# Attention pass: logits rotated over three PSUM banks, the turned row maxima moved to a shared bank, and a new issue order on the tensor engine

A Trainium2 kernel in raw Bass, reviewed for correctness before it was run.

## The reference

~~~python
import numpy as np
import jax
import jax.numpy as jnp
def _softmax(x, axis=-1):
    return jax.nn.softmax(x, axis=axis)
def _gelu(x):
    return jax.nn.gelu(x, approximate=True)
def _silu(x):
    return jax.nn.silu(x)
def _sigmoid(x):
    return jax.nn.sigmoid(x)
def _layernorm(x, axis=-1, eps=1e-05):
    m = jnp.mean(x, axis=axis, keepdims=True)
    v = jnp.var(x, axis=axis, keepdims=True)
    return (x - m) / jnp.sqrt(v + eps)
def _scatter_add(tgt, idx, src, axis=0):
    return tgt.at[idx].add(src)
def _segment_sum(src, seg, n):
    return jax.ops.segment_sum(src, seg, n)
kernel_name = 'mk_prb_d1_jaxref_r8_7519e2'
def setup_inputs(seed: int=0):
    np.random.seed(seed)
    _w = jnp.asarray
    def _L0_attn_setup():
        import jax, jax.numpy as jnp
        import numpy as np
        import math
        D_MODEL = 128
        N_HEADS = 16
        D_K = D_MODEL // N_HEADS
        BATCH = 4
        SEQ = 256
        TRAINING_PROGRESS = 0.25
        CONVERGENCE_PHASE = 0.5
        TENSION = abs(1.0 - 1.0)
        def _pos_encoding(seq_len, d, yellow):
            phase_mod = 0.1 * math.sin(2.0 * math.pi * TRAINING_PROGRESS)
            i_even = jnp.arange(0, d, 2, dtype=jnp.float32)
            denom = jnp.power(10000.0, 2.0 * i_even / d) * (1.0 + yellow * phase_mod)
            pos = jnp.arange(seq_len, dtype=jnp.float32)
            ang = pos[:, None] / denom[None, :]
            pe = jnp.zeros((seq_len, d), jnp.float32)
            pe = pe.at[:, 0::2].set(jnp.sin(ang))
            pe = pe.at[:, 1::2].set(jnp.cos(ang))
            return pe
        key = jax.random.key(seed)
        ks = jax.random.split(key, 8)
        x = jax.random.normal(ks[0], (BATCH, SEQ, D_MODEL), dtype=jnp.float32)
        rby = jax.random.uniform(ks[1], (3,), dtype=jnp.float32)
        s = 0.02
        Wq = jax.random.normal(ks[2], (D_MODEL, D_MODEL), dtype=jnp.float32) * s
        Wk = jax.random.normal(ks[3], (D_MODEL, D_MODEL), dtype=jnp.float32) * s
        Wv = jax.random.normal(ks[4], (D_MODEL, D_MODEL), dtype=jnp.float32) * s
        Wo = jax.random.normal(ks[5], (D_MODEL, D_MODEL), dtype=jnp.float32) * s
        bq = jnp.zeros((D_MODEL,), jnp.float32)
        bk = jnp.zeros((D_MODEL,), jnp.float32)
        bv = jnp.zeros((D_MODEL,), jnp.float32)
        bo = jnp.zeros((D_MODEL,), jnp.float32)
        ln_gamma = jnp.ones((D_MODEL,), jnp.float32)
        ln_beta = jnp.zeros((D_MODEL,), jnp.float32)
        return {'x': x, 'rby': rby, 'Wq': Wq, 'bq': bq, 'Wk': Wk, 'bk': bk, 'Wv': Wv, 'bv': bv, 'Wo': Wo, 'bo': bo, 'ln_gamma': ln_gamma, 'ln_beta': ln_beta}
    _L0_attn_in = _L0_attn_setup()
    def _L0_ffn_setup():
        import jax, jax.numpy as jnp
        import numpy as np
        HIDDEN = 128
        FFN = 4 * HIDDEN
        NUM_EXPERTS = 8
        TOP_K = 2
        B, S = (4, 256)
        key = jax.random.key(seed)
        ks = jax.random.split(key, 7)
        scale = 0.02
        return {'x': jax.random.normal(ks[0], (B, S, HIDDEN), dtype=jnp.float32), 'gate_w': jax.random.normal(ks[1], (HIDDEN, NUM_EXPERTS), dtype=jnp.float32) * scale, 'gate_b': jnp.zeros((NUM_EXPERTS,), dtype=jnp.float32), 'w1': jax.random.normal(ks[2], (NUM_EXPERTS, HIDDEN, FFN), dtype=jnp.float32) * scale, 'b1': jnp.zeros((NUM_EXPERTS, FFN), dtype=jnp.float32), 'w2': jax.random.normal(ks[3], (NUM_EXPERTS, FFN, HIDDEN), dtype=jnp.float32) * scale, 'b2': jnp.zeros((NUM_EXPERTS, HIDDEN), dtype=jnp.float32)}
    _L0_ffn_in = _L0_ffn_setup()
    _d = {'L0_attn_x': _L0_attn_in['x'], 'L0_attn_rby': _L0_attn_in['rby'], 'L0_attn_Wq': _L0_attn_in['Wq'], 'L0_attn_bq': _L0_attn_in['bq'], 'L0_attn_Wk': _L0_attn_in['Wk'], 'L0_attn_bk': _L0_attn_in['bk'], 'L0_attn_Wv': _L0_attn_in['Wv'], 'L0_attn_bv': _L0_attn_in['bv'], 'L0_attn_Wo': _L0_attn_in['Wo'], 'L0_attn_bo': _L0_attn_in['bo'], 'L0_attn_ln_gamma': _L0_attn_in['ln_gamma'], 'L0_attn_ln_beta': _L0_attn_in['ln_beta'], 'L0_ffn_gate_w': _L0_ffn_in['gate_w'], 'L0_ffn_gate_b': _L0_ffn_in['gate_b'], 'L0_ffn_w1': _L0_ffn_in['w1'], 'L0_ffn_b1': _L0_ffn_in['b1'], 'L0_ffn_w2': _L0_ffn_in['w2'], 'L0_ffn_b2': _L0_ffn_in['b2']}
    _x0 = _d['L0_attn_x']
    _d['L0_attn_x'] = jax.random.normal(jax.random.fold_in(jax.random.key(seed), 1), (4, 1024, 128), dtype=_x0.dtype)
    del _x0
    return _d
def reference(L0_attn_x, L0_attn_rby, L0_attn_Wq, L0_attn_bq, L0_attn_Wk, L0_attn_bk, L0_attn_Wv, L0_attn_bv, L0_attn_Wo, L0_attn_bo, L0_attn_ln_gamma, L0_attn_ln_beta, L0_ffn_gate_w, L0_ffn_gate_b, L0_ffn_w1, L0_ffn_b1, L0_ffn_w2, L0_ffn_b2):
    def _L0_attn_ref(x, rby, Wq, bq, Wk, bk, Wv, bv, Wo, bo, ln_gamma, ln_beta):
        import jax, jax.numpy as jnp
        import numpy as np
        import math
        D_MODEL = 128
        N_HEADS = 16
        D_K = D_MODEL // N_HEADS
        BATCH = 4
        SEQ = 256
        TRAINING_PROGRESS = 0.25
        CONVERGENCE_PHASE = 0.5
        TENSION = abs(1.0 - 1.0)
        def _pos_encoding(seq_len, d, yellow):
            phase_mod = 0.1 * math.sin(2.0 * math.pi * TRAINING_PROGRESS)
            i_even = jnp.arange(0, d, 2, dtype=jnp.float32)
            denom = jnp.power(10000.0, 2.0 * i_even / d) * (1.0 + yellow * phase_mod)
            pos = jnp.arange(seq_len, dtype=jnp.float32)
            ang = pos[:, None] / denom[None, :]
            pe = jnp.zeros((seq_len, d), jnp.float32)
            pe = pe.at[:, 0::2].set(jnp.sin(ang))
            pe = pe.at[:, 1::2].set(jnp.cos(ang))
            return pe
        B, S, d = x.shape
        red, blue, yellow = (rby[0], rby[1], rby[2])
        x = x + _pos_encoding(S, d, yellow)[None, :, :]
        def proj(W, b):
            return (x @ W.T + b).reshape(B, S, N_HEADS, D_K).transpose(0, 2, 1, 3)
        Q, K, V = (proj(Wq, bq), proj(Wk, bk), proj(Wv, bv))
        scale = jnp.sqrt(D_K * (1.0 + TENSION * red))
        logits = jnp.einsum('bhqd,bhkd->bhqk', Q, K) / scale
        scale_matrix = 1.0 + red * 0.1 + blue * 0.05 + yellow * 0.15
        logits = logits * scale_matrix
        attn = jax.nn.softmax(logits, axis=-1)
        eps_adaptive = 0.1 * math.sin(2.0 * math.pi * CONVERGENCE_PHASE)
        out = jnp.einsum('bhqk,bhkd->bhqd', attn, V) * (1.0 + yellow * eps_adaptive)
        out = out.transpose(0, 2, 1, 3).reshape(B, S, d)
        out = out @ Wo.T + bo
        x = x + out
        mean = jnp.mean(x, axis=-1, keepdims=True)
        var = jnp.var(x, axis=-1, keepdims=True)
        eps_rby = 1e-05 * (1.0 + blue * 0.1)
        gamma_rby = ln_gamma * (1.0 + red * 0.1 + yellow * 0.05)
        normalized = (x - mean) / jnp.sqrt(var + eps_rby)
        return normalized * gamma_rby + ln_beta
    def _L0_ffn_ref(x, gate_w, gate_b, w1, b1, w2, b2):
        import jax, jax.numpy as jnp
        import numpy as np
        HIDDEN = 128
        FFN = 4 * HIDDEN
        NUM_EXPERTS = 8
        TOP_K = 2
        B, S = (4, 256)
        b, s, h = x.shape
        xt = x.reshape(b * s, h)
        probs = jax.nn.softmax(xt @ gate_w + gate_b, axis=-1)
        _, idx = jax.lax.top_k(probs, TOP_K)
        one_hot = jax.nn.one_hot(idx, NUM_EXPERTS, dtype=xt.dtype)
        mask = (one_hot.sum(axis=1) > 0).astype(xt.dtype)
        h1 = jax.nn.relu(jnp.einsum('th,ehf->etf', xt, w1) + b1[:, None, :])
        out_e = jnp.einsum('etf,efh->eth', h1, w2) + b2[:, None, :]
        out = jnp.einsum('eth,te->th', out_e, mask)
        return out.reshape(b, s, h)
    x = L0_attn_x
    xn = _layernorm(x, axis=-1)
    x = x + _L0_attn_ref(xn, L0_attn_rby, L0_attn_Wq, L0_attn_bq, L0_attn_Wk, L0_attn_bk, L0_attn_Wv, L0_attn_bv, L0_attn_Wo, L0_attn_bo, L0_attn_ln_gamma, L0_attn_ln_beta) + _L0_ffn_ref(xn, L0_ffn_gate_w, L0_ffn_gate_b, L0_ffn_w1, L0_ffn_b1, L0_ffn_w2, L0_ffn_b2)
    return x
_drawn_inputs = setup_inputs
def setup_inputs(seed=0):
    import zlib
    import numpy as np
    out = dict(_drawn_inputs(seed))
    spreads = {'L0_attn_bq': (0.0, 0.8),
     'L0_attn_bk': (0.0, 0.8),
     'L0_attn_bv': (0.0, 0.787),
     'L0_attn_bo': (0.0, 0.1),
     'L0_attn_ln_gamma': (1.0, 0.2),
     'L0_attn_ln_beta': (0.0, 0.1),
     'L0_ffn_gate_b': (0.0, 0.1),
     'L0_ffn_b1': (0.0, 0.371),
     'L0_ffn_b2': (0.0, 0.1)}
    factors = {'L0_attn_Wq': 8.0, 'L0_attn_Wk': 8.0, 'L0_attn_Wv': 4.215, 'L0_attn_Wo': 3.356}
    for name, (base, spread) in spreads.items():
        noise = np.random.default_rng([zlib.crc32(name.encode()), seed]).standard_normal(out[name].shape)
        drawn = base * np.exp(spread * noise) if base else spread * noise
        out[name] = jnp.asarray(drawn.astype(out[name].dtype))
    for name, factor in factors.items():
        out[name] = (out[name] * factor).astype(out[name].dtype)
    return out
~~~

## The kernel before

This version passed the check below.

Parts that the change does not touch are left out, as marked.

~~~python
from contextlib import ExitStack
import concourse.bass as bass
from concourse import mybir
F32 = mybir.dt.float32
BF16 = mybir.dt.bfloat16
F32R = mybir.dt.float32r
ALU = mybir.AluOpType
ACT = mybir.ActivationFunctionType
AX_X = mybir.AxisListType.X
P = 128
B, S, D = 4, 1024, 128
H, DK = 16, 8
NT = S // P
E, F = 8, 512
FT = F // P
CH = 512
NC = S // CH
U = 4
NG = H // U
NU = B * NG
NW = NU * NC
PARTS = 3
PROD = PARTS * PARTS * DK
KR = 96
KR2 = KR + PARTS
RING = 4
HALF = 2 * S
ITEMS = 16
LEAD = 3
PI = 3.14159265358979
PI_DOWN = 3.1415925
TILES = E * FT
CHUNKS = B * NC
LAG = 2
PARTS_STORES = PARTS * NG * 16
TAIL_STEPS = 16
ORDER = "I01P23TI"
TENSION = abs(1.0 - 1.0)
PHASE = 0.1
EPS_ADAPTIVE = 0.1 * 1.2246467991473532e-16
ROUND = 1.5 * 2.0 ** 23
TWO_PI_HI = 6.28125
TWO_PI_LO = 6.283185307179586 - 6.28125
class Chain:
    def __init__(self, eng, sem):
        self.eng, self.sem, self.n, self.base, self.outer = eng, sem, 0, 0, []
    def done(self, ins):
        ins.then_inc(self.sem, 1)
        self.n += 1
    def settle(self):
        self.eng.wait_ge(self.sem, self.base + self.n)
    def link(self, ins):
        self.done(ins)
        self.settle()
    def turn(self, i, per_turn):
        self.outer.append((self.base, self.n, per_turn))
        self.base = self.base + i * per_turn
    def end_turns(self, turns):
        self.base, start, per_turn = self.outer.pop()
        assert self.n - start == per_turn, (self.n - start, per_turn)
        self.n = start + turns * per_turn
def row(vec, n=P):
    return vec.partition_broadcast(n)
def build(nc, x, rby, wqT, bq, wkT, bk, wvT, bv, woT, bo, gamma, beta, gate_w, gate_b, w1, b1T, w2, b2T,
          ident_in, freq, pos, rank_in, out):
    with ExitStack() as whole:
        def sb(ctx, name, shape, dt=F32):
            return ctx.enter_context(nc.sbuf_tensor(name, shape, dt))
        def sem(name):
            return whole.enter_context(nc.semaphore(name))
        qk_parts = nc.dram_tensor("qk_parts", (2, NU, PARTS, DK, U, S), BF16, kind="Internal").ap()
        mask_rows = nc.dram_tensor("mask_rows", (B, E, S), BF16, kind="Internal").ap()
        xp_rows = nc.dram_tensor("xp_rows", (B, S, D), F32, kind="Internal").ap()
        attn_sums = nc.dram_tensor("attn_sums", (2, B, P, S), F32, kind="Internal").ap()
        bank = whole.enter_context(nc.psum_tensor("bank", [P, 8, CH], F32))
        X = sb(whole, "X", [P, B * NT, D])
        V = sb(whole, "V", [P, B * NT, D])
        ident = sb(whole, "ident", [P, P])
        wo = sb(whole, "wo", [P, D])
        bo_row = sb(whole, "bo_row", [P, D])
# ... lines 81 to 147 left out
        item_ready = sem("item_ready")
        item_read = sem("item_read")
        max_ready = sem("max_ready")
        max_turned = sem("max_turned")
        maxT_ready = sem("maxT_ready")
        maxT_parts = sem("maxT_parts")
        max_in = sem("max_in")
# ... lines 155 to 175 left out
        def two_banks(i):
            return bank[:, i:i + 2, :].rearrange("p c s -> p (c s)")
        with ExitStack() as experts:
            W1H = sb(experts, "W1H", [P, E, F], F32R)
# ... lines 180 to 184 left out
            XTH = sb(experts, "XTH", [P, B * S], F32R)
            XTL = sb(experts, "XTL", [P, B * S], F32R)
            with ExitStack() as one:
# ... lines 188 to 220 left out
                with nc.Block() as block:
# ... lines 222 to 261 left out
                    def _(act):
# ... lines 263 to 274 left out
                        def front(b, first=False):
# ... lines 276 to 278 left out
                            act.wait_ge(xn_turned, b + 1)
                            nc.scalar.copy(xnT[:], two_banks(0)).then_inc(xnT_ready, 1)
                            nc.scalar.copy(XTH[:, bass.ds(b * S, S)], two_banks(0)).then_inc(xnT_ready, 1)
                            act.wait_ge(xp_turned, b + 1)
                            nc.scalar.copy(xpT[:], two_banks(2)).then_inc(xpT_ready, 1)
                            act.wait_ge(prob_in, b + 1)
                            nc.scalar.activation(gate[:, 2], gate[:, 1], ACT.Exp).then_inc(prob_exp, 1)
# ... lines 286 to 301 left out
                            act.wait_ge(q_rest, b + 1)
                            nc.scalar.copy(parts[:, 0, 1, :], q32[:]).then_inc(q_second, 1)
                            act.wait_ge(k_rest, b + 1)
                            nc.scalar.copy(parts[:, 1, 1, :], k32[:]).then_inc(k_second, 1)
                            if not first:
                                act.wait_ge(mask_stored, b * 16)
                            act.wait_ge(mask_turned, b + 1)
                            nc.scalar.copy(maskT[:], bank[0:E, 6:8, :].rearrange("p c s -> p (c s)")).then_inc(maskT_ready, 1)
                            if not first:
                                act.wait_ge(low_ready, 2 * b)
                            act.wait_ge(experts_in, b * (3 * 16) + 3 * 16)
                            pair = bass.ds(b * (E // B), E // B)
                            nc.scalar.copy(W1H[:, pair, :], raw[:, 0]).then_inc(high_ready, 1)
                            nc.scalar.copy(W2H[:, pair, :], raw[:, 1]).then_inc(high_ready, 1)
                        front(0, first=True)
                        with act.Fori(1, B) as b:
                            front(b)
                    @block.vector
                    def _(dve):
# ... lines 321 to 349 left out
                        ch.link(v.tensor_scalar(QSCALE, QSCALE, TMP, None, ALU.mult))
                        v.tensor_scalar(bqk[:, 0:1], bqk[:, 0:1], QSCALE, None, ALU.mult).then_inc(q_scaled, 1)
                        for b in range(B):
                            dve.wait_ge(x_in[b], 16)
# ... lines 354 to 358 left out
                        ch.settle()
                        v.tensor_scalar(var, mean_var[:, :, 1], 1e-5, None, ALU.add).then_inc(var_ready, 1)
                        dve.wait_ge(sine_ready, 2)
                        ch.link(v.tensor_tensor(half_sin[:], half_sin[:], half_sin[:], ALU.mult))
# ... lines 363 to 379 left out
                        GATE_STEPS = 16
# ... lines 381 to 449 left out
                    def _(pe):
                        mm, turned = nc.tensor.matmul, nc.tensor.transpose
                        pe.wait_ge(weights_in, 5 * 16)
                        def front(b, first=False):
# ... lines 454 to 462 left out
                            for t in range(NT):
                                last = turned(bank[:, 2 + t // 4, (t % 4) * P:(t % 4 + 1) * P], xs[:, t, :], ident[:])
                            last.then_inc(xp_turned, 1)
                            if not first:
                                pe.wait_ge(maskT_ready, b)
                            pe.wait_ge(xnT_ready, 2 * b + 2)
                            for t in range(NT):
                                last = mm(bank[:, 7, t * E:(t + 1) * E], xnT[:, t * P:(t + 1) * P], gw[:], start=True, stop=True)
                            last.then_inc(gate_ready, 1)
                            pe.wait_ge(xpT_ready, b + 1)
                            for c in range(NC):
                                last = mm(bank[:, 4 + c, :], wq[:], xpT[:, c * CH:(c + 1) * CH], start=True, stop=True)
                            last.then_inc(q_ready, 1)
                            for c in range(NC):
                                last = mm(bank[:, c, :], wk[:], xpT[:, c * CH:(c + 1) * CH], start=True, stop=True)
                            last.then_inc(k_ready, 1)
                            for t in range(NT):
                                last = mm(bank[:, 2 + t // 4, (t % 4) * P:(t % 4 + 1) * P], xpT[:, t * P:(t + 1) * P], wv[:],
                                          start=True, stop=True)
                            last.then_inc(v_ready, 1)
                            pe.wait_ge(mask_ready, b + 1)
                            for t in range(NT):
                                last = turned(bank[0:E, 6 + t // 4, (t % 4) * P:(t % 4 + 1) * P], mask[:, t, :], ident[:])
                            last.then_inc(mask_turned, 1)
                        front(0, first=True)
                        with pe.Fori(1, B) as b:
                            front(b)
            HIDDEN = (0, 1, 6, 7)
            CREDIT_SPLIT, CREDIT_USED, CREDIT_RELU, CREDIT_SUM, CREDIT_BASE = 2, 4, 8, 2, 1
            with ExitStack() as one:
                mask_all = sb(one, "mask_all", [P, 2, E, CH], BF16)
                hid = sb(one, "hid", [P, 2, CH])
                HH = sb(one, "HH", [P, FT, CH], F32R)
                HL = sb(one, "HL", [P, FT, CH], F32R)
                masked = sb(one, "masked", [P, 2, CH])
                acc = sb(one, "acc", [P, CH])
                with nc.Block() as block:
                    @block.sync
                    def _(sp):
                        def load_mask(c):
                            b, half = c >> 1, c & 1
                            if not isinstance(c, int):
                                b = b & (B - 1)
                                sp.compute_val(b)
# ... lines 507 to 509 left out
                            elif c:
                                sp.wait_ge(mask_spread, c * 16)
                            sp.dma_start(mask_all[:, bass.ds(half, 1)].rearrange("p o e s -> p (o e) s"),
                                         mask_rows[bass.ds(b, 1), :, bass.ds(half * CH, CH)].rearrange(
                                             "o e s -> (o e) s").partition_broadcast(P)).then_inc(mask_spread, 16)
                        load_mask(0)
# ... lines 516 to 520 left out
                    def _(act):
                        with act.Fori(0, CHUNKS) as c:
                            for j in range(TILES):
# ... lines 524 to 526 left out
                                act.wait_ge(hid_used, n - 3 + CREDIT_USED)
                                nc.scalar.activation(hid[:, j % 2, :], bank[:, HIDDEN[t], :], ACT.Relu,
                                                     bias=B1[:, e, t:t + 1]).then_inc(hid_relu, 1)
                                nc.scalar.activation(HH[:, t, :], bank[:, HIDDEN[t], :], ACT.Relu,
                                                     bias=B1[:, e, t:t + 1]).then_inc(hid_relu, 1)
                    @block.vector
                    def _(dve):
# ... lines 534 to 544 left out
                        def take(c, e, first=False):
                            n = c * E + e
                            dve.wait_ge(hid_used, n * FT + FT + CREDIT_USED)
                            if e == 0:
                                dve.wait_ge(mask_spread, c * 16 + 16)
                                if not first:
                                    dve.wait_ge(acc_turned, c)
                            dst = acc[:] if e == 0 else masked[:, e % 2, :]
                            v.scalar_tensor_tensor(dst, bank[:, 2 + e % 2, :], B2[:, e:e + 1],
                                                   mask_all[:, bass.ds(c & 1, 1), e, :].rearrange("p o s -> p (o s)"),
                                                   ALU.add, ALU.mult).then_inc(sum_read, 1)
                        def add(c, e):
# ... lines 557 to 560 left out
                        def give(c):
                            dve.wait_ge(acc_turned, c + 1)
                            xt = X[:, bass.ds(c * (NT // NC), NT // NC), :]
                            v.tensor_tensor(xt, xt, bank[:, 5, :].rearrange("p (t d) -> p t d", d=D),
                                            ALU.add).then_inc(base_ready, 1)
                        def chunk(c, first=False):
                            for j in range(TILES):
                                e = j // FT
                                split(c, j)
                                if j % FT == 2 and e:
                                    take(c, e - 1, first)
                                if j % FT == 3 and e > 1:
                                    add(c, e - 1)
                                if not first and j == 2:
                                    take(c - 1, E - 1)
                                if not first and j == 3:
                                    add(c - 1, E - 1)
                                if not first and j == 7:
                                    give(c - 1)
                        dve.wait_ge(beta_added, B)
# ... lines 581 to 587 left out
                    def _(pool):
                        for b in range(B):
                            xt = X[:, b * NT:(b + 1) * NT, :]
                            nc.gpsimd.tensor_tensor(xt, xt, beta_row[:].unsqueeze(1).to_broadcast([P, NT, D]),
                                                    ALU.add).then_inc(beta_added, 1)
                    @block.tensor
                    def _(pe):
                        mm, turned = nc.tensor.matmul, nc.tensor.transpose
                        def first_weights(c, j):
                            e, t, n = j // FT, j % FT, c * TILES + j
                            pe.wait_ge(hid_relu, 2 * (n - 3) + CREDIT_RELU)
                            dst, cols, at = bank[:, HIDDEN[t], :], slice(t * P, (t + 1) * P), bass.ds(c * CH, CH)
                            mm(dst, W1H[:, e, cols], XTH[:, at], start=True, stop=False)
                            mm(dst, W1H[:, e, cols], XTL[:, at], start=False, stop=False)
                            mm(dst, W1L[:, e, cols], XTH[:, at], start=False, stop=True).then_inc(hid_ready, 1)
                        def second_weights(c, j):
                            e, t = j // FT, j % FT
                            if t == 0:
                                pe.wait_ge(sum_read, c * E + e - 1 + CREDIT_SUM)
                            pe.wait_ge(hid_split, c * TILES + j + 1 + CREDIT_SPLIT)
                            dst, cols = bank[:, 2 + e % 2, :], slice(t * P, (t + 1) * P)
                            mm(dst, W2H[:, e, cols], HH[:, t, :], start=(t == 0), stop=False)
                            mm(dst, W2H[:, e, cols], HL[:, t, :], start=False, stop=False)
                            last = mm(dst, W2L[:, e, cols], HH[:, t, :], start=False, stop=(t == FT - 1))
                            last.then_inc(hid_used, 1)
                        def turn(c):
                            pe.wait_ge(acc_ready, c * (E - 1) + E - 1)
                            pe.wait_ge(base_ready, c + CREDIT_BASE)
                            for t in range(NT // NC):
                                last = turned(bank[:, 5, t * P:(t + 1) * P], acc[:, t * P:(t + 1) * P], ident[:])
                            last.then_inc(acc_turned, 1)
                        def chunk(c, first=False):
                            for j in range(TILES):
                                first_weights(c, j)
                                if j >= LAG:
                                    second_weights(c, j - LAG)
                                elif not first:
                                    second_weights(c - 1, TILES + j - LAG)
                                if j == 5 and not first:
                                    turn(c - 1)
                        chunk(0, first=True)
                        with pe.Fori(1, CHUNKS) as c:
                            chunk(c)
                        second_weights(CHUNKS - 1, TILES - 2)
                        second_weights(CHUNKS - 1, TILES - 1)
                        turn(CHUNKS - 1)
        STEPS = NT
        WIDE = (4, 5, 0, 1)
        CREDIT_AV, CREDIT_EXP, CREDIT_ITEM, CREDIT_PAIR, CREDIT_TURNED = STEPS, 2, 2, 1, 1
        CREDIT_MAX, CREDIT_SUMS = PARTS * 16, 2 * U * 16
        UC = U * S
        LOADS = 2 * PARTS
        CREDIT_UNIT = LOADS * 16
        with ExitStack() as two:
            QS = sb(two, "QS", [KR2, RING * UC], BF16)
            KS = sb(two, "KS", [KR2, RING * UC], BF16)
            probs = sb(two, "probs", [P, 2, U, CH])
            VS = sb(two, "VS", [P, STEPS, U, 32])
            row_max = sb(two, "row_max", [P, ITEMS])
            neg_max = sb(two, "neg_max", [P, ITEMS])
            maxT = sb(two, "maxT", [ITEMS, P])
            zeros = sb(two, "zeros", [ITEMS, P])
            max_rest = sb(two, "max_rest", [ITEMS, P])
            max_parts = sb(two, "max_parts", [ITEMS, PARTS, P], BF16)
            sums = sb(two, "sums", [P, 2, CH])
            blank = sb(two, "blank", [KR - PROD, S], BF16)
            one_row = sb(two, "one_row", [PARTS, S], BF16)
            with nc.Block() as block:
                @block.sync
                def _(sp):
                    def ahead(*values):
                        for value in values:
                            if not isinstance(value, int):
                                sp.compute_val(value)
                    def load_unit(u):
                        slot = u & (RING - 1)
                        ahead(slot)
                        cols = bass.ds(slot * UC, UC)
                        sp.wait_ge(unit_in, u * (LOADS * 16) + CREDIT_UNIT)
                        for i in range(PARTS):
                            rows = slice(i * PARTS * DK, (i + 1) * PARTS * DK)
                            sp.dma_start(KS[rows, cols], qk_parts[1, bass.ds(u, 1)].rearrange(
                                "o n d u s -> (o n d) (u s)")).then_inc(unit_in, 16)
                            q = qk_parts[0, bass.ds(u, 1), i].rearrange("o d u s -> (o d) (u s)")
                            sp.dma_start(QS[rows, cols], q.unsqueeze(0).to_broadcast([PARTS, DK, UC])).then_inc(unit_in, 16)
                    def load_max(v):
# ... lines 674 to 677 left out
                        for n in range(PARTS):
                            sp.dma_start(QS[KR + n:KR + n + 1, bass.ds(slot * HALF, HALF)],
                                         max_parts[:, n, :]).then_inc(max_in, 16)
                    def store_sums(w):
                        b, g, c = (w >> 3) & (B - 1), (w >> 1) & (NG - 1), w & (NC - 1)
                        ahead(b, g, c)
                        sp.wait_ge(sums_out, w + 1 + CREDIT_PAIR)
                        sp.wait_ge(sums_stored, w * (U * 16) + CREDIT_SUMS)
                        for u in range(U):
                            dst = attn_sums[:, bass.ds(b, 1), bass.ds(g * (U * DK) + u * DK, DK), bass.ds(c * CH, CH)]
                            sp.dma_start(dst.rearrange("m o d q -> (m o) d q"),
                                         sums[32 * u:32 * u + 2 * DK, bass.ds(c, 1), :]).then_inc(sums_stored, 16)
                    with sp.Fori(0, RING) as u:
                        load_unit(u)
                    with sp.Fori(0, LEAD) as v:
                        load_max(v)
                    load_max(LEAD)
                    with sp.Fori(0, NU - RING) as u:
                        store_sums(2 * u)
                        load_max(2 * u + (LEAD + 1))
                        store_sums(2 * u + 1)
                        ahead((u + RING) & (RING - 1))
                        sp.wait_ge(av_done, u * (NC * STEPS) + (NC * STEPS + CREDIT_AV))
                        load_unit(u + RING)
                        load_max(2 * u + (LEAD + 2))
                    with sp.Fori(2 * (NU - RING), NW - LEAD - 1) as w:
                        store_sums(w)
                        load_max(w + (LEAD + 1))
                    with sp.Fori(NW - LEAD - 1, NW) as w:
                        store_sums(w)
                    sp.wait_ge(sums_stored, NW * (U * 16) + CREDIT_SUMS)
                @block.tensor
                def _(pe):
                    mm = nc.tensor.matmul
                    def max_item(i, v):
                        if i == 0:
                            pe.wait_ge(unit_in, (v >> 1) * (LOADS * 16) + (LOADS * 16 + CREDIT_UNIT))
                        pe.wait_ge(item_read, v * ITEMS + (i - 1 + CREDIT_ITEM))
                        head, tile = i // NT, i % NT
                        at = (v & 7) * HALF + head * S
                        for c in range(NC):
                            last = mm(bank[:, 2 * (i % 2) + c, :], QS[0:KR, bass.ds(at + tile * P, P)],
                                      KS[0:KR, bass.ds(at + c * CH, CH)], start=True, stop=True)
                        last.then_inc(item_ready, 1)
                    def turn_max(v):
                        pe.wait_ge(max_ready, v + 1)
                        pe.wait_ge(maxT_ready, v + CREDIT_TURNED)
                        nc.tensor.transpose(bank[0:ITEMS, 7, 0:P], neg_max[:], ident[:]).then_inc(max_turned, 1)
                    def logits(w, t, u, wide=False, after_narrow=False):
                        if t == 0 and u == 0:
                            pe.wait_ge(max_in, (w >> 1) * (2 * PARTS * 16) + (2 * PARTS * 16 + CREDIT_MAX))
                        back = U if wide and not (after_narrow and t == 0) else 2
                        pe.wait_ge(exp_out, w * (STEPS * U) + (t * U + u + 1 - back + CREDIT_EXP))
                        at = ((w >> 1) & (RING - 1)) * UC + u * S
                        mm(bank[:, WIDE[u] if wide else 4 + u % 2, :], KS[:, bass.ds(at + t * P, P)],
                           QS[:, bass.ds(at + (w & 1) * CH, CH)], start=True, stop=True).then_inc(logits_ready, 1)
                    def product(w, t):
                        if t == 0:
                            pe.wait_ge(sums_out, w + CREDIT_PAIR)
                        pe.wait_ge(v_staged, (w >> 1) * STEPS + (t + 1))
                        pe.wait_ge(exp_out, w * (STEPS * U) + (t * U + U + CREDIT_EXP))
                        for u in range(U):
                            last = mm(bank[32 * u:32 * u + 32, 6, :], VS[:, t, u, :], probs[:, t % 2, u, :],
                                      start=(t == 0), stop=(t == STEPS - 1))
                        last.then_inc(av_done, 1)
                    def pair(w, items=True, turn=True, before=True):
                        wide = dict(wide=not items, after_narrow=turn)
                        if not items and turn:
                            pe.wait_ge(item_read, NW * ITEMS + CREDIT_ITEM)
                        for t in range(STEPS):
                            k = 0
                            for what in (ORDER if items else "01P2T3"):
                                if what in "0123":
                                    logits(w, t, int(what), **wide)
                                elif what == "I":
                                    max_item(2 * t + k, w + LEAD)
                                    k += 1
                                elif what == "P" and t:
                                    product(w, t - 1)
                                elif what == "P" and before:
                                    product(w - 1, STEPS - 1)
                                elif what == "T" and turn and t == 1:
                                    turn_max(w + (LEAD - 1))
                            if "T" not in ORDER and turn and t == 2:
                                turn_max(w + (LEAD - 1))
                    pe.wait_ge(pads_first, 2 * 16)
                    for i in range(ITEMS):
                        max_item(i, 0)
                    pe.wait_ge(pads_rest, 3 * 16)
                    with pe.Fori(1, LEAD) as v:
                        for i in range(ITEMS):
                            max_item(i, v)
                            if i == 3:
                                turn_max(v - 1)
                    pair(0, before=False)
                    with pe.Fori(1, NW - LEAD) as w:
                        pair(w)
                    pair(NW - LEAD, items=False)
                    with pe.Fori(NW - LEAD + 1, NW) as w:
                        pair(w, items=False, turn=False)
                    product(NW - 1, STEPS - 1)
                @block.scalar
                def _(act):
                    def pad(dst, src, signal):
                        rows, times = src.shape[0], dst.shape[1] // S
                        act.dma_start(dst.rearrange("p (n s) -> p n s", s=S),
                                      src[:].unsqueeze(1).to_broadcast([rows, times, S])).then_inc(signal, 16)
                    act.wait_ge(blank_ready, 2)
                    for operand in (KS, QS):
                        pad(operand[PROD:KR, 0:UC], blank, pads_first)
                    for operand in (KS, QS):
                        pad(operand[PROD:KR, UC:RING * UC], blank, pads_rest)
                    pad(KS[KR:KR2, :], one_row, pads_rest)
                    def take_turned(v):
                        act.wait_ge(max_turned, v + 1)
                        act.wait_ge(maxT_parts, v + 1)
                        nc.scalar.copy(maxT[:], bank[0:ITEMS, 7, 0:P]).then_inc(maxT_ready, 1)
                    def take_sums(w):
                        act.wait_ge(av_done, w * STEPS + (STEPS + CREDIT_AV))
                        act.wait_ge(sums_stored, w * (U * 16) + CREDIT_SUMS - U * 16)
                        nc.scalar.copy(sums[:, bass.ds(w & 1, 1), :].rearrange("p o q -> p (o q)"),
                                       bank[:, 6, :]).then_inc(sums_out, 1)
                    def exponentials(w, wide=False, turn=True, before=True):
                        for t in range(STEPS):
                            act.wait_ge(av_done, w * STEPS + (t - 1 + CREDIT_AV))
                            for u in range(U):
                                act.wait_ge(logits_ready, w * (STEPS * U) + (t * U + u + 1))
                                nc.scalar.activation(probs[:, t % 2, u, :], bank[:, WIDE[u] if wide else 4 + u % 2, :],
                                                     ACT.Exp).then_inc(exp_out, 1)
                                if before and t == 0 and u == 1:
                                    take_sums(w - 1)
                                if turn and t == 2 and u == 1:
                                    take_turned(w + (LEAD - 1))
                    for v in range(LEAD - 1):
                        take_turned(v)
                    exponentials(0, before=False)
                    with act.Fori(1, NW - LEAD) as w:
                        exponentials(w)
                    exponentials(NW - LEAD, wide=True)
                    with act.Fori(NW - LEAD + 1, NW) as w:
                        exponentials(w, wide=True, turn=False)
                    take_sums(NW - 1)
                @block.vector
                def _(dve):
                    v_ = nc.vector
                    v_.memset(blank[:], 0.0).then_inc(blank_ready, 1)
                    v_.memset(one_row[:], 1.0).then_inc(blank_ready, 1)
                    v_.memset(row_max[:, 0:1], 0.0).then_inc(item_read, CREDIT_ITEM)
                    v_.memset(row_max[:, 1:2], 0.0).then_inc(exp_out, CREDIT_EXP)
                    v_.memset(row_max[:, 2:3], 0.0).then_inc(av_done, CREDIT_AV)
                    v_.memset(row_max[:, 3:4], 0.0).then_inc(sums_stored, CREDIT_SUMS)
                    v_.memset(row_max[:, 4:5], 0.0).then_inc(max_in, CREDIT_MAX)
                    v_.memset(row_max[:, 7:8], 0.0).then_inc(unit_in, CREDIT_UNIT)
                    v_.memset(row_max[:, 5:6], 0.0).then_inc(sums_out, CREDIT_PAIR)
                    v_.memset(row_max[:, 6:7], 0.0).then_inc(maxT_parts, 1)
                    v_.memset(row_max[:, 8:9], 0.0).then_inc(maxT_ready, CREDIT_TURNED)
                    def reduce_item(i, v):
                        dve.wait_ge(item_ready, v * ITEMS + (i + 1))
                        v_.tensor_reduce(row_max[:, i:i + 1], two_banks(2 * (i % 2)), AX_X,
                                         ALU.max).then_inc(item_read, 1)
                    def negate(v):
                        dve.wait_ge(item_read, v * ITEMS + (ITEMS + CREDIT_ITEM))
                        v_.tensor_scalar(neg_max[:], row_max[:], -1.0, None, ALU.mult).then_inc(max_ready, 1)
                        dve.wait_ge(max_ready, v + 1)
                    with dve.Fori(0, NW) as v:
                        for i in range(ITEMS):
                            reduce_item(i, v)
                        negate(v)
                @block.gpsimd
                def _(pool):
                    ch = Chain(pool, pool_chain)
                    def stage_v(u, t):
                        pool.wait_ge(av_done, u * (NC * STEPS) + (t + 1))
                        pool.wait_ge(ones_set, 1)
                        at = bass.ds(((u >> 2) & (B - 1)) * NT + t, 1)
                        nc.gpsimd.tensor_copy(VS[:, t, :, 0:DK],
                                              V[:, at, bass.ds((u & (NG - 1)) * (U * DK), U * DK)].rearrange(
                                                  "p o (u d) -> p (o u) d", d=DK)).then_inc(v_staged, 1)
                    def split_max(v):
                        pool.wait_ge(maxT_ready, v + 1 + CREDIT_TURNED)
                        pool.wait_ge(max_in, v * (PARTS * 16) + CREDIT_MAX)
                        pool.wait_ge(ones_set, 1)
                        ch.link(nc.gpsimd.tensor_tensor(max_parts[:, 0, :], maxT[:], zeros[:], ALU.add))
                        ch.link(nc.gpsimd.tensor_tensor(max_rest[:], maxT[:], max_parts[:, 0, :], ALU.subtract))
                        ch.link(nc.gpsimd.tensor_tensor(max_parts[:, 1, :], max_rest[:], zeros[:], ALU.add))
                        nc.gpsimd.tensor_tensor(max_parts[:, 2, :], max_rest[:], max_parts[:, 1, :],
# ... lines 864 to 870 left out
                    with pool.Fori(0, NU - 1) as u:
                        ch.turn(u, 2 * 3)
                        split_max(2 * u + 2)
                        stage_v(u + 1, 0)
# ... lines 875 to 879 left out
        with ExitStack() as three:
            numer = sb(three, "numer", [P, B, S])
            denom = sb(three, "denom", [P, B, S])
            XP = sb(three, "XP", [P, B * NT, D])
# ... lines 884 to 889 left out
            with nc.Block() as block:
# ... lines 891 to 903 left out
                def _(act):
                    for b in range(B):
# ... lines 906 to 911 left out
                        last.then_inc(row_norm, NT)
                @block.tensor
                def _(pe):
                    for b in range(B):
# ... lines 916 to 918 left out
                        for t in range(NT):
                            last = nc.tensor.matmul(bank[:, 2 * (b % 2) + t // 4, (t % 4) * P:(t % 4 + 1) * P],
                                                    outT[:, b % 2, t * P:(t + 1) * P], wo[:], start=True, stop=True)
                        last.then_inc(proj_ready, 1)
                @block.vector
                def _(dve):
# ... lines 925 to 933 left out
                    def statistics(b):
# ... lines 935 to 947 left out
                        ch.settle()
                        v.tensor_scalar(v8[:, h], mean_var2[:, :, 1], LN_EPS, None, ALU.add).then_inc(row_var, 1)
                    def scale_rows(b):
                        h = b % 2
# ... lines 952 to 954 left out
                        ch.link(v.tensor_tensor(r8[:, h], r8[:, h], s8[:, h], ALU.add))
                        ch.link(v.tensor_scalar(r8[:, h], r8[:, h], 0.5, None, ALU.mult))
                        ch.link(v.reciprocal(r8[:, h], r8[:, h]))
                        v.scalar_tensor_tensor(shift[:, h], mean_var2[:, :, 0], -1.0, r8[:, h], ALU.mult,
# ... lines 959 to 990 left out
def kernel(**inputs):
# ... lines 992 to 1013 left out
    for name, a in laid.items():
        arrays[f"in_{name}"] = np.ascontiguousarray(a)
        args.append(nc.dram_tensor(f"in_{name}", arrays[f"in_{name}"].shape, mybir.dt.from_np(a.dtype),
                                   kind="ExternalInput").ap())
    out = nc.dram_tensor("out_0", (B, S, D), F32, kind="ExternalOutput").ap()
# ... lines 1019 to 1021 left out
~~~

## The change

The attention pass gives the narrow logits a third PSUM bank, so that the tensor engine can run further ahead of the exponentials. Bank 7 is freed for this by putting the transposed row maxima into bank 2, which the odd max items also use, with waits on `item_read` before the transpose and on `maxT_ready` before the next odd item. The step order becomes `"01P2T3II"`, so the logits and the product are issued ahead of the two max items of each step.

~~~diff
--- before.py
+++ after.py
@@ -33,9 +33,9 @@
 CHUNKS = B * NC
 LAG = 2
 PARTS_STORES = PARTS * NG * 16
 TAIL_STEPS = 16
-ORDER = "I01P23TI"
+ORDER = "01P2T3II"
 TENSION = abs(1.0 - 1.0)
 PHASE = 0.1
 EPS_ADAPTIVE = 0.1 * 1.2246467991473532e-16
 ROUND = 1.5 * 2.0 ** 23
@@ -631,9 +631,13 @@
                         second_weights(CHUNKS - 1, TILES - 2)
                         second_weights(CHUNKS - 1, TILES - 1)
                         turn(CHUNKS - 1)
         STEPS = NT
-        WIDE = (4, 5, 0, 1)
+        TURNED = 2
+        NARROW = (4, 5, 7)
+        WIDE = (4, 5, 7, 0)
+        def logits_bank(t, u, wide):
+            return bank[:, WIDE[u] if wide else NARROW[(t * U + u) % len(NARROW)], :]
         CREDIT_AV, CREDIT_EXP, CREDIT_ITEM, CREDIT_PAIR, CREDIT_TURNED = STEPS, 2, 2, 1, 1
         CREDIT_MAX, CREDIT_SUMS = PARTS * 16, 2 * U * 16
         UC = U * S
         LOADS = 2 * PARTS
@@ -708,29 +712,35 @@
                     sp.wait_ge(sums_stored, NW * (U * 16) + CREDIT_SUMS)
                 @block.tensor
                 def _(pe):
                     mm = nc.tensor.matmul
-                    def max_item(i, v):
+                    def max_item(i, v, turned=None):
                         if i == 0:
                             pe.wait_ge(unit_in, (v >> 1) * (LOADS * 16) + (LOADS * 16 + CREDIT_UNIT))
+                        if i == turned:
+                            pe.wait_ge(maxT_ready, v + CREDIT_TURNED)
                         pe.wait_ge(item_read, v * ITEMS + (i - 1 + CREDIT_ITEM))
                         head, tile = i // NT, i % NT
                         at = (v & 7) * HALF + head * S
                         for c in range(NC):
                             last = mm(bank[:, 2 * (i % 2) + c, :], QS[0:KR, bass.ds(at + tile * P, P)],
                                       KS[0:KR, bass.ds(at + c * CH, CH)], start=True, stop=True)
                         last.then_inc(item_ready, 1)
-                    def turn_max(v):
+                    def turn_max(v, items):
                         pe.wait_ge(max_ready, v + 1)
-                        pe.wait_ge(maxT_ready, v + CREDIT_TURNED)
-                        nc.tensor.transpose(bank[0:ITEMS, 7, 0:P], neg_max[:], ident[:]).then_inc(max_turned, 1)
+                        if items:
+                            pe.wait_ge(item_read, (v + 1) * ITEMS + (items + CREDIT_ITEM))
+                        nc.tensor.transpose(bank[0:ITEMS, TURNED, 0:P], neg_max[:], ident[:]).then_inc(max_turned, 1)
                     def logits(w, t, u, wide=False, after_narrow=False):
                         if t == 0 and u == 0:
                             pe.wait_ge(max_in, (w >> 1) * (2 * PARTS * 16) + (2 * PARTS * 16 + CREDIT_MAX))
-                        back = U if wide and not (after_narrow and t == 0) else 2
+                        if wide:
+                            back = 2 if after_narrow and t == 0 else U
+                        else:
+                            back = 2 if t == 0 and u < 2 else len(NARROW)
                         pe.wait_ge(exp_out, w * (STEPS * U) + (t * U + u + 1 - back + CREDIT_EXP))
                         at = ((w >> 1) & (RING - 1)) * UC + u * S
-                        mm(bank[:, WIDE[u] if wide else 4 + u % 2, :], KS[:, bass.ds(at + t * P, P)],
+                        mm(logits_bank(t, u, wide), KS[:, bass.ds(at + t * P, P)],
                            QS[:, bass.ds(at + (w & 1) * CH, CH)], start=True, stop=True).then_inc(logits_ready, 1)
                     def product(w, t):
                         if t == 0:
                             pe.wait_ge(sums_out, w + CREDIT_PAIR)
@@ -749,27 +759,25 @@
                             for what in (ORDER if items else "01P2T3"):
                                 if what in "0123":
                                     logits(w, t, int(what), **wide)
                                 elif what == "I":
-                                    max_item(2 * t + k, w + LEAD)
+                                    max_item(2 * t + k, w + LEAD, turned=3)
                                     k += 1
                                 elif what == "P" and t:
                                     product(w, t - 1)
                                 elif what == "P" and before:
                                     product(w - 1, STEPS - 1)
                                 elif what == "T" and turn and t == 1:
-                                    turn_max(w + (LEAD - 1))
-                            if "T" not in ORDER and turn and t == 2:
-                                turn_max(w + (LEAD - 1))
+                                    turn_max(w + (LEAD - 1), 2 if items else 0)
                     pe.wait_ge(pads_first, 2 * 16)
                     for i in range(ITEMS):
                         max_item(i, 0)
                     pe.wait_ge(pads_rest, 3 * 16)
                     with pe.Fori(1, LEAD) as v:
                         for i in range(ITEMS):
-                            max_item(i, v)
+                            max_item(i, v, turned=5)
                             if i == 3:
-                                turn_max(v - 1)
+                                turn_max(v - 1, 4)
                     pair(0, before=False)
                     with pe.Fori(1, NW - LEAD) as w:
                         pair(w)
                     pair(NW - LEAD, items=False)
@@ -790,9 +798,9 @@
                     pad(KS[KR:KR2, :], one_row, pads_rest)
                     def take_turned(v):
                         act.wait_ge(max_turned, v + 1)
                         act.wait_ge(maxT_parts, v + 1)
-                        nc.scalar.copy(maxT[:], bank[0:ITEMS, 7, 0:P]).then_inc(maxT_ready, 1)
+                        nc.scalar.copy(maxT[:], bank[0:ITEMS, TURNED, 0:P]).then_inc(maxT_ready, 1)
                     def take_sums(w):
                         act.wait_ge(av_done, w * STEPS + (STEPS + CREDIT_AV))
                         act.wait_ge(sums_stored, w * (U * 16) + CREDIT_SUMS - U * 16)
                         nc.scalar.copy(sums[:, bass.ds(w & 1, 1), :].rearrange("p o q -> p (o q)"),
@@ -801,9 +809,9 @@
                         for t in range(STEPS):
                             act.wait_ge(av_done, w * STEPS + (t - 1 + CREDIT_AV))
                             for u in range(U):
                                 act.wait_ge(logits_ready, w * (STEPS * U) + (t * U + u + 1))
-                                nc.scalar.activation(probs[:, t % 2, u, :], bank[:, WIDE[u] if wide else 4 + u % 2, :],
+                                nc.scalar.activation(probs[:, t % 2, u, :], logits_bank(t, u, wide),
                                                      ACT.Exp).then_inc(exp_out, 1)
                                 if before and t == 0 and u == 1:
                                     take_sums(w - 1)
                                 if turn and t == 2 and u == 1:
~~~

## The check

The check is the build for the chip, then a run in the instruction-level simulator with its race detector on. The run must end, and the outputs must be finite and agree with the reference within bounds. The ways it can end:

A. it passes
B. a data race: two accesses to the same memory (SBUF, PSUM or DRAM) that nothing orders, a PSUM bank conflict among them
C. a semaphore race: a wait that different increments can meet, or an increment or clear that is not ordered with a wait and can change what the wait sees
D. deadlock or hang: instructions wait on each other for ever, whether the build finds the cycle, the simulator stops, or the run times out
E. NaN or inf turns up in an output or on the way
F. wrong values: finite, but they differ from the reference by more than the check allows
G. a read of memory that was never written or still holds another tile's data, or an access out of bounds
H. the build refuses the kernel: no space, an operand or instruction that the hardware rules do not allow, or a check of the builder such as low-precision accumulation
I. the chip stops the program with an error

## The review, before the run

**Narrow logits banks.** The index `(t * U + u) % 3` restarts at each `w`.
- A pair has 32 logits, and indices 29, 30 and 31 end in banks 7, 4 and 5.
- The next pair's indices 0 and 1 take banks 4 and 5, both last used two logits back. `back = 2 if t == 0 and u < 2` covers that.
- Index 2 takes bank 7, last used five back, and waits for three back. From index 3 on the distance is exactly three.
- With `CREDIT_EXP` = 2, the first waits are 1, 2, 2 and 3. Safe.
- PE and ACT both use `logits_bank`, so they agree on the bank.

**Wide logits.** `WIDE = (4, 5, 7, 0)`. In the first wide pair, t = 0 waits two back, which covers banks 4, 5 and 7. Bank 0 is covered by `pe.wait_ge(item_read, NW * ITEMS + CREDIT_ITEM)`. Later steps wait four back. Bank 2 is left to the last transpose. Safe.

**Bank 2, items to transpose.** Odd items write banks 2 and 3.
- In the prologue, `turn_max(v - 1, 4)` waits for `item_read` ≥ 16v + 6, so items 0 to 3 of `v` have been read.
- In a pair, `turn_max(w + 2, 2)` waits for 16(w + 3) + 4, so items 0 and 1 have been read. Item 1 was the last writer of bank 2. Safe.

**Bank 2, transpose to the next odd item, prologue.** Item 5 of `v` waits for `maxT_ready` ≥ v + 1. ACT reaches this through the unconditional `for v in range(LEAD - 1): take_turned(v)`. `take_turned(1)` also needs the Pool split of 0, which does not depend on later PE work. Safe.

**Bank 2, transpose to the next odd item, inside a pair.** This is the place that deserves the least trust. The call is `max_item(2 * t + k, w + LEAD, turned=3)`. With both `I` letters at the end of the step, t = 1 issues items 2 and 3. Item 3 therefore sits before every logit of t = 2.

Its wait is `pe.wait_ge(maxT_ready, v + CREDIT_TURNED)` with v = w + 3. At w = 0 that is 4. The semaphore holds the credit of 1 plus `take_turned(0)` and `take_turned(1)`, so 3. The fourth increment is `take_turned(2)`.

ACT runs `take_turned(2)` only under `if turn and t == 2 and u == 1:`, after the exponentials of t = 2, u = 0 and u = 1. This condition is unchanged.
- ACT finishes indices 0 to 7.
- It passes the `av_done` wait for t = 2, because `product(0, 0)` was issued at t = 1.
- It then stands at `logits_ready` ≥ 9. PE has issued eight logits, and `logits_ready` has no credit among the memsets.
- PE will issue logit 8 only after item 3, and item 3 waits for ACT.

Both engines run their queues in order, so neither can pass. DVE then waits for `item_ready` of item 3, and Pool's `split_max(2)` waits for the same missing `maxT_ready`.

The old kernel had no such cycle. Its transpose had bank 7 to itself, and of ACT's copies `turn_max` waited only for the preceding turn's. The new reuse wait needs ACT's copy within step 1, or the guarded odd item after the t = 2 logits.

**Anything earlier?** The first block is untouched. The prologue's transposes, reads and rewrites of bank 2 are ordered by `item_read`, `max_turned` and `maxT_ready`. `neg_max` is rewritten only after later items, which PE issues behind the transpose. Shapes and dtypes are unchanged, and the transpose output still covers 16 partitions by 128 columns. No race or build refusal is visible before `pair(0)` stops.

Chances: A 2%, B 1.5%, C 0.5%, D 95%, E 0.2%, F 0.4%, G 0.2%, H 0.1%, I 0.1%.

Forecast: D

## The result

The version deadlocked.

~~~text
DeadlockException: Deadlock detected!
simulate(): machine quiescent with 8 timeline(s) still parked — deadlock:
  core 0 I-3406: parked on SemWait { wait: SyncWait { sync_type: semaphore, id: 170, ant_name: Some("maxT_ready"), wait_mode: sem_ge_imm, wait_value: Some(4), wait_reg: None }, receive_overhead_ns: 12 }
  core 0 I-4775: parked on SemWait { wait: SyncWait { sync_type: semaphore, id: 173, ant_name: Some("logits_ready"), wait_mode: sem_ge_imm, wait_value: Some(9), wait_reg: None }, receive_overhead_ns: 8 }
  core 0 I-4777: parked on DeviceAcquire { device: Engine { engine: Activation, component: WAIT_STAGE }, role: OTHER, parts: DeviceParts { mask: 65535, mode: 0 } }
  core 0 I-4779: parked on DeviceAcquire { device: Engine { engine: Activation, component: WAIT_STAGE }, role: OTHER, parts: DeviceParts { mask: 65535, mode: 0 } }
  core 0 I-5319: parked on SemWait { wait: SyncWait { sync_type: semaphore, id: 166, ant_name: Some("item_ready"), wait_mode: sem_ge_reg, wait_value: None, wait_reg: Some("DVE_tmp_5316") }, receive_overhead_ns: 7 }
  core 0 I-5321: parked on DeviceAcquire { device: Engine { engine: DVE, component: WAIT_STAGE }, role: OTHER, parts: DeviceParts { mask: 65535, mode: 0 } }
  core 0 I-6096: parked on SemWait { wait: SyncWait { sync_type: semaphore, id: 171, ant_name: Some("maxT_parts"), wait_mode: sem_ge_reg, wait_value: None, wait_reg: Some("SP_tmp_2586") }, receive_overhead_ns: 0 }
  core 0 I-6268: parked on SemWait { wait: SyncWait { sync_type: semaphore, id: 170, ant_name: Some("maxT_ready"), wait_mode: sem_ge_reg, wait_value: None, wait_reg: Some("Pool_tmp_5432") }, receive_overhead_ns: 8 }
  Core 0: ACT waits for PE, PE waits for ACT.
  The program has branches, so an instruction said to be still to come may never run.
  Core 0: ACT is stuck at I-4775 (Activation, kernel.py:813): logits_ready (Sem173) is 8 and must be >= 9. PE I-3410 (Matmult, kernel.py:742) would add 1, but comes 3 instructions after I-3406, where PE is stuck; 119 more instructions would add to it.
  Core 0: PE is stuck at I-3406 (EventSemaphore, just before kernel.py:725): maxT_ready (Sem170) is 3 and must be >= 4. ACT I-4780 (TensorCopy, kernel.py:802) would add 1, but comes 3 instructions after I-4775, where ACT is stuck; 2 more instructions would add to it.
  Core 0: SP is stuck at I-6096 (FusedRegOps, just before kernel.py:683): maxT_parts (Sem171) is 3 and must be >= 4. PL I-5457 (TensorTensor, kernel.py:871) would add 1, but comes 8 instructions after I-6268, where PL is stuck; 1 more instruction would add to it.
[cut]
~~~

## The repair

A later version passed the same check. Against the failing version:

~~~diff
--- before.py
+++ after.py
@@ -29,18 +29,19 @@
 LEAD = 3
 PI = 3.14159265358979
 PI_DOWN = 3.1415925
 TILES = E * FT
 CHUNKS = B * NC
 LAG = 2
 PARTS_STORES = PARTS * NG * 16
 TAIL_STEPS = 16
 ORDER = "01P2T3II"
+TAKE = int(max(c for c in ORDER.split("T")[0] if c in "0123"))
 TENSION = abs(1.0 - 1.0)
 PHASE = 0.1
 EPS_ADAPTIVE = 0.1 * 1.2246467991473532e-16
 ROUND = 1.5 * 2.0 ** 23
 TWO_PI_HI = 6.28125
 TWO_PI_LO = 6.283185307179586 - 6.28125
 class Chain:
     def __init__(self, eng, sem):
         self.eng, self.sem, self.n, self.base, self.outer = eng, sem, 0, 0, []
@@ -808,19 +809,19 @@
                     def exponentials(w, wide=False, turn=True, before=True):
                         for t in range(STEPS):
                             act.wait_ge(av_done, w * STEPS + (t - 1 + CREDIT_AV))
                             for u in range(U):
                                 act.wait_ge(logits_ready, w * (STEPS * U) + (t * U + u + 1))
                                 nc.scalar.activation(probs[:, t % 2, u, :], logits_bank(t, u, wide),
                                                      ACT.Exp).then_inc(exp_out, 1)
                                 if before and t == 0 and u == 1:
                                     take_sums(w - 1)
-                                if turn and t == 2 and u == 1:
+                                if turn and t == 1 and u == TAKE:
                                     take_turned(w + (LEAD - 1))
                     for v in range(LEAD - 1):
                         take_turned(v)
                     exponentials(0, before=False)
                     with act.Fori(1, NW - LEAD) as w:
                         exponentials(w)
                     exponentials(NW - LEAD, wide=True)
                     with act.Fori(NW - LEAD + 1, NW) as w:
                         exponentials(w, wide=True, turn=False)
~~~

## Which parts matter

Each of these was run through the same check:

- only the part of the repair at lines 38 to 38 (from `TENSION = abs(1.0 - 1.0)`) of the failing version: deadlocked, as before

## Why

**The lines.** Two lines do not fit together. On the tensor engine, the change adds a reuse guard for bank 2, switched on by `max_item(2 * t + k, w + LEAD, turned=3)`:

`pe.wait_ge(maxT_ready, v + CREDIT_TURNED)`

On the scalar engine, the copy that satisfies this guard stays at its old place, behind `if turn and t == 2 and u == 1:`.

**PE's order in `pair(0, before=False)`.** The order string is `"01P2T3II"`.
- t = 0 issues four logits and items 0 and 1 of v = 3.
- t = 1 issues two logits, `product(0, 0)`, a third logit, `turn_max(2, 2)`, the fourth logit, item 2, then the guard of item 3.
- The first logit of t = 2, the ninth in all, comes after that guard.

**ACT's order in `exponentials(0, before=False)`.** After eight exponentials it waits at t = 2, u = 0 for `logits_ready` ≥ 9. The u = 1 exponential follows, and only then `take_turned(2)`.

**The arithmetic.** The guard asks for 3 + 1 = 4. `maxT_ready` holds the credit of 1 plus `take_turned(0)` and `take_turned(1)`, which makes 3. The fourth increment belongs to `take_turned(2)`. `logits_ready` has no credit and stands at 8. These are the tool's figures: PE at I-3406 with 3 against 4, ACT at I-4775 with 8 against 9. The ACT copy I-4780 that would release PE comes after I-4775. The PE matmul I-3410 that would release ACT comes after I-3406.

The other engines are consequences. DVE waits on `item_ready`, Pool's `split_max(2)` counts to the same missing `maxT_ready` of 4, and SP waits for the `maxT_parts` that Pool would raise.

**Why the old kernel ran.** The transpose had bank 7 to itself. Its `turn_max(2)` asked only for `maxT_ready` ≥ 3, already met by the prologue. No PE instruction of step 1 needed ACT's copy from step 2.

**The order string is not the cause by itself.** Under the old `"I01P23TI"`, item 3 was also the last thing issued at t = 1. The new guard with the old string would, by the code, close the same cycle (not run).

**The repair.** `if turn and t == 1 and u == TAKE:` cures the fault. `TAKE` evaluates to 2, the last logit issued before `T`. ACT now copies after the exponential of t = 1, u = 2. That needs seven logits and the transpose, and PE issues all of these before item 3's guard. `maxT_parts` ≥ 3 is met by the credit and the splits of 0 and 1. PE then passes its guard and reaches the logits of t = 2. The wide order `"01P2T3"` also places `T` after `2`, so the same position serves there.

The guard itself is untouched, so bank 2 is still protected. The wait is now satisfiable, and the check has not merely been silenced.

The `TAKE = ...` line alone deadlocked as before. It only supplies the name that the new condition uses. The condition without it has not been run.

**Not settled.** The move to t = 1 looks decisive, and the exact u does not. By the code, u = 1 or u = 3 at t = 1 would also break the cycle, because neither needs a logit issued after the guard (not run). Changing only `t == 2` to `t == 1` is therefore a smaller candidate repair (not run).

## On a chip

A chip would very likely hang too, because both waits are ordinary semaphore waits in the program itself; no chip run is shown. The Trainium skill's page "TensorE: Matmul & The Clock Gate" says that ScalarE's queue is strict FIFO and that TensorE pulls only weight loads ahead while its matmuls stay in program order, so neither engine could slip past its wait. The Trainium skill's page "Debugging Trainium Hangs" lists unsatisfiable semaphore waits among the causes of a hang, seen as an execute timeout.

## The review in hindsight

The review was right, and it named both blocked waits with the values the tool printed: `maxT_ready` 3 against 4 and `logits_ready` 8 against 9. The deciding step was to place item 3's guard in PE's order ahead of the logits of t = 2, and then to find the fourth increment on ACT under the unchanged `if turn and t == 2 and u == 1:`. Its remark that the reuse wait needs "ACT's copy within step 1" is what the repair does.

One correct sentence could mislead: "With both `I` letters at the end of the step, t = 1 issues items 2 and 3" reads as if the new order string mattered to the cycle. Under `"I01P23TI"` the second `I` is also last in the step, so item 3 would stand before the t = 2 logits there too (not run). The cause is the shared bank's new guard set against the old place of the copy.

## What to carry to other kernels

When a buffer is moved into a bank that something else rewrites, the consumer's release of it can become a wait for the bank's next writer, earlier than before. Place that new wait in that writer's program order, place the releasing instruction in the consumer's order, and check that whatever the release and the instructions ahead of it need from the waiting engine, directly or through other engines, is issued ahead of the wait. Count both semaphores with their credits on the first trip. Here one step's difference in where ACT copied was enough to deadlock, and moving the copy one step earlier made the check pass.
